# A change to a kernel

A Trainium2 kernel in raw Bass. Each change is traced through the code before it is run; then its result is given, and at the end why.

## The inputs

From the reference program:

~~~python
kernel_name = 'mk_xattn_ffn_d1_seqx_r8_0d5e2b'
~~~

The reference program's inputs, by name, type and shape:

~~~text
x: float32 [4, 256, 256]
ctx_512: float32 [4, 256, 64]
L0_xattn_W_k: float32 [64, 64]
L0_xattn_b_k: float32 [64]
L0_xattn_ln_gamma: float32 [256]
L0_xattn_ln_beta: float32 [256]
L0_ffn_router_w: float32 [32, 256]
L0_ffn_router_b: float32 [32]
L0_ffn_gate_w: float32 [32, 192, 256]
L0_ffn_up_w: float32 [32, 192, 256]
L0_ffn_down_w: float32 [32, 256, 192]
L0_ffn_shared_gate_w: float32 [192, 256]
L0_ffn_shared_up_w: float32 [192, 256]
L0_ffn_shared_down_w: float32 [256, 192]
~~~

## The kernel

This version passes the check below. Parts that the changes do not touch are left out, as marked.

~~~python
from contextlib import ExitStack
import concourse.bass as bass
from concourse import mybir
F32 = mybir.dt.float32
BF16 = mybir.dt.bfloat16
I32 = mybir.dt.int32
U32 = mybir.dt.uint32
ALU = mybir.AluOpType
ACT = mybir.ActivationFunctionType
AX = mybir.AxisListType
P = 128
B, S, H = 4, 256, 256
D = 64
NE, TOPK, I = 32, 4, 192
ROUTED_SCALE = 1.8
T = B * S
NT = T // P
TB = S // P
HALF = NT // 2
RSQRT_BITS = 0x5F3759DF
HC = H // P
GU = 2 * I
ROW = H + NE
PAIRS = NE // 2
HALF_ROWS = 64
SPILL_PAIRS = 15
OFTEN = 4
SPILL_SLOTS = 64
TILES = NE + SPILL_SLOTS // 2
SLOTS = 8
RING = 8
LEAD = 3
GROUP = 4
SHARED = NE
LATE = 20
I0, I1 = 128, 64
LN_EPS, SIM_EPS = 1e-5, 1e-6
SIM_SCALE = float(H) ** -0.5
def build(nc, x, ctxT, wkT, bk, gamma, beta, routerT, router_b, w_gu, w_da, w_db, out):
    es = ExitStack()
    with es:
        def sb(name, shape, dt=F32):
            return es.enter_context(nc.sbuf_tensor(name, shape, dt))
        def pb(name):
            return es.enter_context(nc.psum_tensor(name, [P, 512], F32))
        def sem(name):
            return es.enter_context(nc.semaphore(name))
        rows_d = nc.dram_tensor("rows_d", [T + P, ROW], F32, kind="Internal").ap()
        acc_d = [nc.dram_tensor(f"acc{n}_d", [T + P, H], F32, kind="Internal").ap() for n in range(2)]
        wgu = sb("wgu", [P, (NE + 1) * HC * GU])
        wda = sb("wda", [P, (NE + 1) * H])
        wdb = sb("wdb", [P, PAIRS + 1, H])
        SCRATCH = (NE - LATE) * HC * GU
        at = [0]
        def scratch(parts, words, dt=F32):
            a = wgu[0:parts, LATE * HC * GU + at[0]:LATE * HC * GU + at[0] + words]
            at[0] += words
            assert at[0] <= SCRATCH
            return a if dt == F32 else a.bitcast(dt)
# ... lines 60 to 74 left out
        NC = NT * TOPK
        oh = scratch(P, NC * NE // 2, BF16)
# ... lines 77 to 91 left out
        idx_pk = scratch(P, 2 * TILES).rearrange("p (v j) -> p v j", v=2)
        idx_a = scratch(P, TILES)
        idx_b = scratch(P, TILES)
        slot_e = scratch(P, SPILL_SLOTS)
        oh4 = oh.rearrange("p (k c e) -> p k c e", k=NT, c=TOPK)
        hits = prod.bitcast(BF16).rearrange("p (s e) -> p s e", s=SPILL_SLOTS)
        prod4 = prod.rearrange("p (k c e) -> p k c e", k=NT, c=TOPK)
        prod3 = prod.rearrange("p (n e) -> p n e", n=NC)
        eqj3 = eqj.rearrange("p (n j) -> p n j", n=NC)
        lists4 = lists.rearrange("p (n v j) -> p n v j", n=NC, v=2)
        eqr3 = eqr.rearrange("p (n r) -> p n r", n=NC)
        xres = sb("xres", [P, NT, H])
        xn = sb("xn", [P, NT, ROW])
        xnT = sb("xnT", [P, HC, T])
        rt_w = sb("rt_w", [P, HC, NE])
        rt_b = sb("rt_b", [1, NE])
# ... lines 108 to 111 left out
        iota_f = sb("iota_f", [P, P])
        iota_b = sb("iota_b", [P, P], BF16)
        pcol = sb("pcol", [P, 1])
        dummy = sb("dummy_row", [P, 1])
        tile_no = sb("tile_no", [P, NT, TOPK], BF16)
        mv = sb("mv", [P, NT, 2])
        rs = sb("rs", [P, NT])
# ... lines 119 to 123 left out
        w4 = sb("w4", [P, NT, TOPK])
        wsum = sb("wsum", [P, NT])
        idxf = sb("idxf", [P, NT, TOPK])
        idx = sb("idx", [P, TILES + 2 * LEAD], I32)
        slot_ei = sb("slot_ei", [P, SPILL_SLOTS], I32)
        spill_oh = sb("spill_oh", [P, SPILL_SLOTS // 2, NE], BF16)
        spills = sb("spills", [P, 1], I32)
        xg = [xn[:, u, :] for u in range(RING)]
        xgT = sb("xgT", [P, 2, HC, P])
        junk = sb("junk", [P, 2, NE])
        sg = sb("sg", [P, 2, I])
        h = sb("h", [P, 2 * I])
        hT = sb("hT", [P, 4 * P])
        y = sb("y", [P, 4, H])
        y_hi = sb("y_hi", [HALF_ROWS, 4, H])
        idx_hi = sb("idx_hi", [HALF_ROWS, SPILL_SLOTS // 2], I32)
        wcol = sb("wcol", [P, 2])
        landing = sb("landing", [P, NT, H])
        ps_x = [pb(f"ps_x{n}") for n in range(2)]
        ps_g = [pb(f"ps_g{n}") for n in range(2)]
        ps_h = [pb(f"ps_h{n}") for n in range(2)]
        ps_y = [pb(f"ps_y{n}") for n in range(2)]
        x_in = [sem(f"x_in{n}") for n in range(2)]
        ctx_in, affine_in, router_in = sem("ctx_in"), sem("affine_in"), sem("router_in")
        w_shared = sem("w_shared")
        w_group = [sem(f"w_group{n}") for n in range(NE // GROUP)]
        w_slot = [sem(f"w_slot{n}") for n in range(SLOTS)]
        dve_const, pool_const, zeroed = sem("dve_const"), sem("pool_const"), sem("zeroed")
        xn_ready = sem("xn_ready")
        xT_done, xT_copied = sem("xT_done"), sem("xT_copied")
        kvT_done, kv_done, kv_copied = sem("kvT_done"), sem("kv_done"), sem("kv_copied")
        oT_done, oT_copied = sem("oT_done"), sem("oT_copied")
        sim_done, sim_read, z_ready, exp_done = sem("sim_done"), sem("sim_read"), sem("z_ready"), sem("exp_done")
        x2_ready, logit_done, logit_copied = sem("x2_ready"), sem("logit_done"), sem("logit_copied")
        top_ready, wexp_done, w_ready, rows_in = sem("top_ready"), sem("wexp_done"), sem("w_ready"), sem("rows_in")
        oh_ready, rank_done = sem("oh_ready"), sem("rank_done")
        eqj_ready, tile_part, places_ready, idx_done = sem("eqj_ready"), sem("tile_part"), sem("places_ready"), sem("idx_done")
        idx_ready, spill_ready = sem("idx_ready"), sem("spill_ready")
        dve_step, pool_step = sem("dve_step"), sem("pool_step")
        s_gu, s_silu, s_mul, s_hT, s_hTc, s_dn, s_sum = (
            sem(n) for n in ("s_gu", "s_silu", "s_mul", "s_hT", "s_hTc", "s_dn", "s_sum"))
        r_xT, r_xTc, r_w, r_gu, r_silu, r_mul, r_hT, r_hTc, r_dn, r_y = (
            sem(n) for n in ("r_xT", "r_xTc", "r_w", "r_gu", "r_silu", "r_mul", "r_hT", "r_hTc", "r_dn", "r_y"))
        gathered = [sem(f"gathered{n}") for n in range(RING)]
        added = [sem(f"added{n}") for n in range(2)]
        acc_in, final, out_done = [sem(f"acc_in{n}") for n in range(4)], sem("final"), sem("out_done")
        def w_up(e, c):
            return wgu[:, (e * HC + c) * GU:(e * HC + c + 1) * GU]
        def w_up_all(e):
            return wgu[:, e * HC * GU:(e + 1) * HC * GU]
        def w_down0(e):
            return wda[:, e * H:(e + 1) * H]
        def w_down1(e):
            at = e % 2 * I1
            return wdb[at:at + I1, e // 2, :]
        def spill_down1(s, n):
            at = s % 2 * I1
            return wdb[at:at + I1, 2 * (s % SLOTS) + n, :]
# ... lines 182 to 190 left out
        def _(sp):
# ... lines 192 to 202 left out
            def load_group(g):
                a, b, done = g * GROUP, (g + 1) * GROUP, w_group[g]
                sp.dma_start(wgu[:, a * HC * GU:b * HC * GU], w_gu[:, a * HC * GU:b * HC * GU]).then_inc(done, 16)
                sp.dma_start(wda[:, a * H:b * H], w_da[:, a * H:b * H]).then_inc(done, 16)
                for t in range(2):
                    sp.dma_start(wdb[t * I1:(t + 1) * I1, a // 2:b // 2, :], by_pair[:, a // 2:b // 2, t, :]).then_inc(done, 16)
            sp.dma_start(w_up_all(SHARED), w_gu[:, SHARED * HC * GU:(SHARED + 1) * HC * GU]).then_inc(w_shared, 16)
            sp.dma_start(w_down0(SHARED), w_da[:, SHARED * H:(SHARED + 1) * H]).then_inc(w_shared, 16)
            sp.dma_start(w_down1(SHARED), w_db[:, SHARED * H:(SHARED + 1) * H]).then_inc(w_shared, 16)
            for g in range(LATE // GROUP):
                load_group(g)
                if g == 0:
                    sp.wait_ge(dve_const, 1)
                    zeros = y[:, :, :].rearrange("p u h -> p (u h)")
                    for acc in acc_d:
                        av = acc.rearrange("(p a) h -> p (a h)", p=P)
                        for n in range(3):
                            words = min(4 * H, 9 * H - n * 4 * H)
                            sp.dma_start(av[:, n * 4 * H:n * 4 * H + words], zeros[:, 0:words]).then_inc(zeroed, 16)
                    sp.dma_start(rows_d[T:T + P, :], zeros[:, 0:ROW]).then_inc(zeroed, 16)
            rv = rows_d[0:T, :].rearrange("(k p) h -> p k h", p=P)
            for n in range(2):
                sp.wait_ge(x2_ready, 4 * n + 4)
                sp.dma_start(rv[:, 4 * n:4 * n + 4, 0:H], xn[:, 4 * n:4 * n + 4, 0:H]).then_inc(rows_in, 16)
            sp.wait_ge(w_ready, 1)
            sp.dma_start(rv[:, :, H:ROW], xn[:, :, H:ROW]).then_inc(rows_in, 16)
            sp.wait_ge(idx_done, 1)
            sp.wait_ge(spill_ready, 1)
            for g in range(LATE // GROUP, NE // GROUP):
                sp.wait_ge(r_dn, 2 * (g - LATE // GROUP) + 2)
                load_group(g)
            def load_spill(s):
                slot = s % SLOTS
                sp.wait_ge(r_dn, 4 * slot + 4 if s < SLOTS else NE + s - SLOTS + 1)
                for n in range(2):
                    e = nc.sync.value_load(slot_ei[0:1, 2 * s + n:2 * s + n + 1], min_val=0, max_val=NE - 1)
                    sp.dma_start(w_up_all(4 * slot + 2 * n), w_gu[:, bass.ds(e * (HC * GU), HC * GU)]).then_inc(w_slot[slot], 16)
                    sp.dma_start(w_down0(4 * slot + 2 * n), w_da[:, bass.ds(e * H, H)]).then_inc(w_slot[slot], 16)
                    sp.dma_start(spill_down1(s, n), w_db[:, bass.ds(e * H, H)]).then_inc(w_slot[slot], 16)
            n_pairs = nc.sync.value_load(spills[0:1, 0:1], min_val=0, max_val=SPILL_PAIRS)
            def spill_loads(first, end):
                for q in range(first, end):
                    with sp.If(n_pairs > q):
                        load_spill(2 * q)
                        load_spill(2 * q + 1)
            spill_loads(0, OFTEN)
            with sp.If(n_pairs > OFTEN):
                spill_loads(OFTEN, SPILL_PAIRS)
            for b in range(2):
                sp.wait_ge(added[b], n_pairs * 32 + 16 * PAIRS)
            for u in range(RING):
                sp.wait_ge(gathered[u], ((n_pairs * 2 + (2 * (PAIRS + LEAD) + RING - 1 - u)) >> 3) * 16)
            av = [a[0:T, :].rearrange("(k p) h -> p k h", p=P) for a in acc_d]
            into = [xnT[:, :, :].rearrange("p c (k h) -> p (c k) h", h=H), landing[:, :, :]]
            for q in range(4):
                for n in range(2):
                    sp.dma_start(into[n][:, 2 * q:2 * q + 2, :], av[n][:, 2 * q:2 * q + 2, :]).then_inc(acc_in[q], 16)
            ov = out.rearrange("(k p) h -> p k h", p=P)
            for q in range(4):
                sp.wait_ge(final, q + 1)
                sp.dma_start(ov[:, 2 * q:2 * q + 2, :], xres[:, 2 * q:2 * q + 2, :]).then_inc(out_done, 16)
            sp.wait_ge(out_done, 64)
        @block.gpsimd
        def _(pool):
            g = nc.gpsimd
            g.memset(ident[:, :], 0.0).then_inc(pool_step, 1)
            g.memset(lower[:, :], 1.0).then_inc(pool_step, 1)
            g.memset(ones[:, :], 1.0)
            pool.wait_ge(pool_step, 2)
            g.affine_select(out=ident[:, :], in_=ident[:, :], compare_op=ALU.not_equal, fill=1.0,
                            base=0, pattern=[[-1, P]], channel_multiplier=1)
            g.affine_select(out=lower[:, :], in_=lower[:, :], compare_op=ALU.is_gt, fill=0.0,
                            base=0, pattern=[[1, P]], channel_multiplier=-1)
            g.iota(iota_f[:, :], pattern=[[1, P]], base=0, channel_multiplier=0, allow_small_or_imprecise_dtypes=True)
            g.iota(iota_b[:, :], pattern=[[1, P]], base=0, channel_multiplier=0, allow_small_or_imprecise_dtypes=True)
            g.iota(pcol[:, :], pattern=[[0, 1]], base=0, channel_multiplier=1, allow_small_or_imprecise_dtypes=True)
            g.iota(dummy[:, :], pattern=[[0, 1]], base=T + P, channel_multiplier=1, allow_small_or_imprecise_dtypes=True)
            g.iota(idx[:, TILES:TILES + 2 * LEAD], pattern=[[0, 2 * LEAD]], base=T, channel_multiplier=1)
            g.iota(tile_no[:, :, :], pattern=[[1, NT], [0, TOPK]], base=1, channel_multiplier=0,
                   allow_small_or_imprecise_dtypes=True).then_inc(pool_const, 1)
            pool.wait_ge(eqj_ready, 1)
            g.tensor_tensor(lists4[:, :, 1, :], eqj3, tile_no[:, :, :].rearrange("p k c -> p (k c)").unsqueeze(2)
                            .to_broadcast([P, NC, TILES]), ALU.mult).then_inc(tile_part, 1)
            def gather(j):
                g.indirect_dma_start(xg[j % RING], None, rows_d, bass.IndirectOffsetOnAxis(ap=idx[:, j:j + 1], axis=0)).then_inc(
                    gathered[j % RING], 16)
            def scatter(j):
                pool.wait_ge(r_y, j + 1)
                if j >= 2:
                    pool.wait_ge(added[j % 2], 16 * (j // 2))
                g.indirect_dma_start(acc_d[j % 2], bass.IndirectOffsetOnAxis(ap=idx[:, j:j + 1], axis=0), y[:, j % 4, :], None,
                                     compute_op=ALU.add).then_inc(added[j % 2], 16)
            def spill_scatter(j):
                s = j - NE
                pool.wait_ge(r_y, j + 1)
                pool.wait_ge(added[0], 16 * (PAIRS + s))
                g.indirect_dma_start(acc_d[0], bass.IndirectOffsetOnAxis(ap=idx[0:HALF_ROWS, j:j + 1], axis=0), y[0:HALF_ROWS, j % 4, :], None,
                                     compute_op=ALU.add).then_inc(added[0], 16)
                pool.wait_ge(added[1], 16 * (PAIRS + s))
                g.indirect_dma_start(acc_d[1], bass.IndirectOffsetOnAxis(ap=idx_hi[:, s:s + 1], axis=0), y_hi[:, j % 4, :], None,
                                     compute_op=ALU.add).then_inc(added[1], 16)
            def pair(m, add):
                add(2 * m)
                add(2 * m + 1)
                gather(2 * (m + LEAD))
                gather(2 * (m + LEAD) + 1)
            pool.wait_ge(zeroed, 16 * 7)
            pool.wait_ge(rows_in, 16 * 3)
            pool.wait_ge(idx_ready, 1)
            for j in range(2 * LEAD):
                gather(j)
            for m in range(PAIRS):
                pair(m, scatter)
            pool.wait_ge(spill_ready, 1)
            n_pairs = g.value_load(spills[0:1, 0:1], min_val=0, max_val=SPILL_PAIRS)
            def spill_pairs(first, end):
                for q in range(first, end):
                    with pool.If(n_pairs > q):
                        pair(PAIRS + q, spill_scatter)
            spill_pairs(0, OFTEN)
            with pool.If(n_pairs > OFTEN):
                spill_pairs(OFTEN, SPILL_PAIRS)
# ... lines 325 to 332 left out
            def copy_xT(n):
                k = n % NT
                act.wait_ge(xT_done, n + 1)
                a.activation(xnT[:, :, k * P:(k + 1) * P], ps_x[n % 2][:, 0:HC * P].rearrange("p (c t) -> p c t", c=HC),
                             ACT.Copy).then_inc(xT_copied, 1)
            def copy_outT(b):
                act.wait_ge(oT_done, b + 1)
                a.activation(outT[:, b * S:(b + 1) * S], ps_y[(b + 1) % 2][0:D, 0:S], ACT.Copy,
                             scale=SIM_SCALE).then_inc(oT_copied, 1)
# ... lines 342 to 366 left out
            def copy_rows_T(j):
                act.wait_ge(r_xT, j + 1)
                a.activation(xgT[:, j % 2, :, :], ps_x[j % 2][:, 0:HC * P].rearrange("p (c t) -> p c t", c=HC), ACT.Copy).then_inc(r_xTc, 1)
            def silu(j):
                act.wait_ge(r_gu, j + 1)
                if j >= 2:
                    act.wait_ge(r_mul, j - 1)
                a.activation(sg[:, j % 2, :], ps_g[j % 2][:, 0:I], ACT.Silu).then_inc(r_silu, 1)
            def pair(m):
                silu(2 * m)
                silu(2 * m + 1)
                act.wait_ge(r_hT, 2 * m + 1)
                a.activation(hT_first[0], ps_h[0][:, 0:P], ACT.Copy).then_inc(r_hTc, 1)
                copy_rows_T(2 * m + 2)
                act.wait_ge(r_hT, 2 * m + 2)
                a.activation(hT[:, P:3 * P], ps_h[1][:, 0:2 * P], ACT.Copy).then_inc(r_hTc, 1)
                copy_rows_T(2 * m + 3)
# ... lines 384 to 389 left out
            def spill_pairs(first, end):
                for q in range(first, end):
                    with act.If(n_pairs > q):
                        pair(PAIRS + q)
# ... lines 394 to 397 left out
        def _(pe):
            t = nc.tensor
            pe.wait_ge(ctx_in, 48)
            pe.wait_ge(dve_const, 2)
            for n in range(2):
                t.matmul(ps_h[n][0:D, :], wkT_s, ctxT_s[:, n * 512:(n + 1) * 512], start=True, stop=True).then_inc(kvT_done, 1)
            for k in range(NT):
                last = t.matmul(ps_y[0][:, k * D:(k + 1) * D], ctxT_s[:, k * P:(k + 1) * P], wkT_s, start=True, stop=True)
            last.then_inc(kv_done, 1)
            def transpose_x(n):
                k = n % NT
                if n < NT:
                    pe.wait_ge(xn_ready, n + 1)
                else:
                    pe.wait_ge(x2_ready, k + 1)
                if n >= 2:
                    pe.wait_ge(xT_copied, n - 1)
                for c in range(HC):
                    last = t.transpose(ps_x[n % 2][:, c * P:(c + 1) * P], xn[:, k, c * P:(c + 1) * P], ident[:, :])
                last.then_inc(xT_done, 1)
            def attend(b):
                pe.wait_ge(xT_copied, 2 * b + 2)
                pe.wait_ge(kv_copied, 3)
                if b >= 2:
                    pe.wait_ge(oT_copied, b - 1)
                for c in range(TB):
                    k = TB * b + c
                    last = t.matmul(ps_y[(b + 1) % 2][0:D, 0:S], kv[:, k * D:(k + 1) * D], xnT[:, c, b * S:(b + 1) * S],
                                    start=(c == 0), stop=(c == TB - 1))
                last.then_inc(oT_done, 1)
            def sim_bank(k):
                return (ps_g, ps_y)[k // HALF][k % HALF // 2][:, k % 2 * S:(k % 2 + 1) * S]
            def similarity(k):
                b = k // TB
                pe.wait_ge(oT_copied, b + 1 if k < HALF else B)
                t.matmul(sim_bank(k), outT[:, k * P:(k + 1) * P], kvT[:, b * S:(b + 1) * S],
                         start=True, stop=True).then_inc(sim_done, 1)
            def route(k):
                pe.wait_ge(xT_copied, NT + k + 1)
                if k == 0:
                    pe.wait_ge(router_in, 32)
                if k >= 2:
                    pe.wait_ge(logit_copied, k - 1)
                for c in range(HC):
                    t.matmul(ps_h[k % 2][:, 0:NE], xnT[:, c, k * P:(k + 1) * P], rt_w[:, c, :], start=(c == 0), stop=False)
                t.matmul(ps_h[k % 2][:, 0:NE], ones_row[:, :], rt_b[:, :], start=False, stop=True).then_inc(logit_done, 1)
# ... lines 444 to 461 left out
            def shared_up(s):
                if s == 0:
                    pe.wait_ge(sim_read, NT)
                if s >= 2:
                    pe.wait_ge(s_mul, s - 1)
                for c in range(HC):
                    last = t.matmul(ps_g[s % 2][:, 0:GU], xnT[:, c, s * P:(s + 1) * P], w_up(SHARED, c),
                                    start=(c == 0), stop=(c == HC - 1))
                last.then_inc(s_gu, 1)
            def shared_transpose(s):
                pe.wait_ge(s_mul, s + 1)
                pe.wait_ge(logit_copied, NT)
                t.transpose(ps_h[s % 2][:, 0:P], shared_h[s % 2][:, 0:I0], ident[:, :])
                t.transpose(ps_h[s % 2][0:I1, P:2 * P], shared_h[s % 2][:, I0:I], ident[:, :]).then_inc(s_hT, 1)
            def shared_down(s):
                pe.wait_ge(s_hTc, s + 1)
                if s >= 2:
                    pe.wait_ge(s_sum, s - 1)
                t.matmul(ps_y[s % 2][:, 0:H], shared_hT0[s % 2], w_down0(SHARED), start=True, stop=False)
                t.matmul(ps_y[s % 2][:, 0:H], shared_hT1[s % 2], w_down1(SHARED), start=False, stop=True).then_inc(s_dn, 1)
            def rank():
                pe.wait_ge(oh_ready, 1)
                pe.wait_ge(xT_copied, 2 * NT)
                for part, m in enumerate((lower, ones)):
                    for c in range(TOPK):
                        last = t.matmul(ps_x[0][:, part * NT * NE:(part + 1) * NT * NE], m[:, :], oh4[:, :, c, :],
                                        start=(c == 0), stop=(c == TOPK - 1))
                last.then_inc(rank_done, 1)
            def make_lists():
                pe.wait_ge(places_ready, 1)
                pe.wait_ge(tile_part, 1)
                for n in range(NC):
                    last = t.matmul(ps_x[1][:, 0:2 * TILES], eqr3[:, n, :], lists4[:, n, :, :], start=(n == 0), stop=(n == NC - 1))
                last.then_inc(idx_done, 1)
# ... lines 496 to 506 left out
            def rows_T(j):
                pe.wait_ge(gathered[j % RING], 16 * (j // RING + 1))
                if j >= 2:
                    pe.wait_ge(r_xTc, j - 1)
                for c in range(HC):
                    last = t.transpose(ps_x[j % 2][:, c * P:(c + 1) * P], xg[j % RING][:, c * P:(c + 1) * P], ident[:, :])
                last.then_inc(r_xT, 1)
            def up(j):
                pe.wait_ge(r_xTc, j + 1)
                if j >= 2:
                    pe.wait_ge(r_mul, j - 1)
                for c in range(HC):
                    last = t.matmul(ps_g[j % 2][:, 0:GU], xgT[:, j % 2, c, :], w_up(j, c), start=(c == 0), stop=(c == HC - 1))
                last.then_inc(r_gu, 1)
            def spill_up(j):
                s = j - NE
                slot = s % SLOTS
                pe.wait_ge(w_slot[slot], 96 * (s // SLOTS + 1))
                pe.wait_ge(r_xTc, j + 1)
                pe.wait_ge(r_mul, j - 1)
                for c in range(HC):
                    for n in range(2):
                        rows = slice(n * HALF_ROWS, (n + 1) * HALF_ROWS)
                        last = t.matmul(ps_g[j % 2][rows, 0:GU], xgT[:, j % 2, c, rows], w_up(4 * slot + 2 * n, c),
                                        start=(c == 0), stop=(c == HC - 1))
                last.then_inc(r_gu, 1)
            def down(m):
                for n in range(2):
                    j = 2 * m + n
                    pe.wait_ge(r_hTc, j + 1)
                    if m >= 1:
                        pe.wait_ge(r_y, j - 1)
                    t.matmul(ps_y[n][:, 0:H], hT_first[n], w_down0(j), start=True, stop=False)
                for n in range(2):
                    t.matmul(ps_y[n][:, 0:H], hT_rest[n], w_down1(2 * m + n), start=False, stop=True).then_inc(r_dn, 1)
# ... lines 542 to 555 left out
            def pair(m, spill):
                a, b = 2 * m, 2 * m + 1
                (spill_up if spill else up)(a)
                (spill_up if spill else up)(b)
                pe.wait_ge(r_mul, a + 1)
                t.transpose(ps_h[0][:, 0:P], h_first[0], ident[:, :]).then_inc(r_hT, 1)
                rows_T(a + 2)
                rows_T(b + 2)
                pe.wait_ge(r_mul, b + 1)
                t.transpose(ps_h[1][:, 0:P], h_first[1], ident[:, :])
                t.transpose(ps_h[1][:, P:2 * P], h[:, 2 * I0:2 * I], ident[:, :]).then_inc(r_hT, 1)
                (spill_down if spill else down)(m)
# ... lines 568 to 576 left out
            def spill_pairs(first, end):
                for q in range(first, end):
                    with pe.If(n_pairs > q):
                        pair(PAIRS + q, True)
# ... lines 581 to 584 left out
        def _(dve):
            v = nc.vector
            steps = [0]
            def step_of(ins):
                steps[0] += 1
                ins.then_inc(dve_step, 1)
                return steps[0]
            def link(ins):
                dve.wait_ge(dve_step, step_of(ins))
            v.memset(y[:, :, :], 0.0).then_inc(dve_const, 1)
            v.memset(ctxT_s[D:D + 1, :], 1.0).then_inc(dve_const, 1)
            v.memset(ones_row[:, :], 1.0)
            v.memset(pre[:, :, :], 0.0)
# ... lines 598 to 609 left out
            def variances(m, n):
                return m[:, n * HALF:(n + 1) * HALF, 1:2].rearrange("p k o -> p (k o)")
            def normalise(k, done):
                v.tensor_scalar(xn[:, k, 0:H], xres[:, k, :], mv[:, k, 0:1], rs[:, k:k + 1],
                                ALU.subtract, ALU.mult).then_inc(done, 1)
            for n in range(2):
                half = range(n * HALF, (n + 1) * HALF)
# ... lines 617 to 685 left out
            def shared_product(s):
                dve.wait_ge(s_silu, s + 1)
                v.tensor_tensor(shared_h[s % 2], ps_g[s % 2][:, I:GU], sg[:, s % 2, :], ALU.mult).then_inc(s_mul, 1)
            def shared_sum(s):
                dve.wait_ge(s_dn, s + 1)
                v.tensor_tensor(xres[:, s, :], ps_y[s % 2][:, 0:H], xres[:, s, :], ALU.add).then_inc(s_sum, 1)
            shared_product(0)
            dve.wait_ge(wexp_done, 1)
            link(v.tensor_reduce(wsum[:, :], w4[:, :, :], AX.X, ALU.add))
            link(v.reciprocal(wsum[:, :], wsum[:, :]))
            link(v.scalar_tensor_tensor(w4[:, :, :], w4[:, :, :], ROUTED_SCALE,
                                        wsum[:, :].unsqueeze(2).to_broadcast([P, NT, TOPK]), ALU.mult, ALU.mult))
            shared_product(1)
            dve.wait_ge(oh_ready, 1)
            link(v.tensor_tensor(prod3, oh.rearrange("p (n e) -> p n e", n=NC),
                                 w4[:, :, :].rearrange("p k c -> p (k c)").unsqueeze(2).to_broadcast([P, NC, NE]), ALU.mult))
            v.tensor_reduce(xn[:, :, H:ROW], prod4.rearrange("p k c e -> p k e c"), AX.X, ALU.add).then_inc(w_ready, 1)
            shared_sum(0)
            shared_product(2)
            shared_sum(1)
# ... lines 706 to 753 left out
            dve.wait_ge(idx_done, 1)
            link(v.tensor_copy(idx_pk[:, :, :], ps_x[1][:, 0:2 * TILES].rearrange("p (v j) -> p v j", v=2)))
            v.scalar_tensor_tensor(idx_a, idx_pk[:, 1, :], float(P), idx_pk[:, 0, :], ALU.mult, ALU.add)
            link(v.tensor_scalar(idx_b, idx_pk[:, 1, :], 0.0, dummy[:, :], ALU.is_equal, ALU.mult))
            v.scalar_tensor_tensor(idx[:, 0:TILES], idx_a, -float(P), idx_b, ALU.add, ALU.add).then_inc(idx_ready, 1)
            shared_sum(6)
            dve.wait_ge(idx_ready, 1)
            v.tensor_copy(idx_hi[:, :], idx[HALF_ROWS:P, NE:TILES])
            v.tensor_copy(slot_ei[:, :], slot_e[:, :])
            link(v.tensor_scalar(spills[:, :], pre[:, 1, 15 + NE:16 + NE], 3.0, None, ALU.add))
            by_half = slot_e.rearrange("p (s n) -> p s n", n=2)
            for n in range(2):
                rows = slice(n * HALF_ROWS, (n + 1) * HALF_ROWS)
                v.tensor_tensor(spill_oh[rows, :, :], iota_f[rows, 0:NE].unsqueeze(1).to_broadcast([HALF_ROWS, SPILL_SLOTS // 2, NE]),
                                by_half[rows, :, n:n + 1].to_broadcast([HALF_ROWS, SPILL_SLOTS // 2, NE]), ALU.is_equal)
            v.tensor_scalar(spills[:, :], spills[:, :], 2, None, ALU.arith_shift_right).then_inc(spill_ready, 1)
            shared_sum(7)
            def product(j):
                dve.wait_ge(r_silu, j + 1)
                n = j % 2
                v.tensor_tensor(h_first[n], ps_g[n][:, I:I + I0], sg[:, n, 0:I0], ALU.mult)
                v.tensor_tensor(h_rest[n], ps_g[n][:, I + I0:GU], sg[:, n, I0:I], ALU.mult).then_inc(r_mul, 1)
            def weighted(j, weight):
                dve.wait_ge(r_dn, j + 1)
                if j >= 4:
                    dve.wait_ge(added[j % 2], 16 * (j // 2) - 16)
                v.tensor_scalar(y[:, j % 4, :], ps_y[j % 2][:, 0:H], weight, None, ALU.mult).then_inc(r_y, 1)
            def spill_weighted(j):
                n, s = j % 2, j - NE
                dve.wait_ge(r_dn, j + 1)
                if s < 4:
                    dve.wait_ge(added[n], 16 * (j // 2) - 16)
                else:
                    for b in range(2):
                        dve.wait_ge(added[b], 16 * (PAIRS + s - 3))
                v.tensor_scalar(y[0:HALF_ROWS, j % 4, :], ps_y[n][0:HALF_ROWS, 0:H], wcol[0:HALF_ROWS, n:n + 1], None, ALU.mult)
                v.tensor_scalar(y_hi[:, j % 4, :], ps_y[n][HALF_ROWS:P, 0:H], wcol[HALF_ROWS:P, n:n + 1], None, ALU.mult).then_inc(r_y, 1)
            def spill_weight(j):
                n = j % 2
                v.scalar_tensor_tensor(junk[:, n, :], xg[j % RING][:, H:ROW], 1.0, spill_oh[:, j - NE, :], ALU.mult, ALU.mult,
                                       accum_out=wcol[:, n:n + 1]).then_inc(r_w, 1)
            dve.wait_ge(zeroed, 16 * 7)
            for m in range(PAIRS):
                product(2 * m)
                product(2 * m + 1)
                for n in range(2):
                    weighted(2 * m + n, xg[(2 * m + n) % RING][:, H + 2 * m + n:H + 2 * m + n + 1])
            dve.wait_ge(spill_ready, 1)
            n_pairs = v.value_load(spills[0:1, 0:1], min_val=0, max_val=SPILL_PAIRS)
            def spill_pairs(first, end):
                for q in range(first, end):
                    with dve.If(n_pairs > q):
                        m = PAIRS + q
                        product(2 * m)
                        product(2 * m + 1)
                        if q >= 1:
                            dve.wait_ge(r_y, 2 * m)
                        for n in range(2):
                            spill_weight(2 * m + n)
                        dve.wait_ge(r_w, 2 * q + 2)
                        for n in range(2):
                            spill_weighted(2 * m + n)
            spill_pairs(0, OFTEN)
            with dve.If(n_pairs > OFTEN):
                spill_pairs(OFTEN, SPILL_PAIRS)
            into = [xnT[:, :, :].rearrange("p c (k h) -> p (c k) h", h=H), landing[:, :, :]]
            for q in range(4):
                dve.wait_ge(acc_in[q], 32)
                part = xres[:, 2 * q:2 * q + 2, :]
                link(v.tensor_tensor(part, into[0][:, 2 * q:2 * q + 2, :], part, ALU.add))
                v.tensor_tensor(part, into[1][:, 2 * q:2 * q + 2, :], part, ALU.add).then_inc(final, 1)
def kernel(x, ctx_512, L0_xattn_W_k, L0_xattn_b_k, L0_xattn_ln_gamma, L0_xattn_ln_beta, L0_ffn_router_w,
           L0_ffn_router_b, L0_ffn_gate_w, L0_ffn_up_w, L0_ffn_down_w, L0_ffn_shared_gate_w,
           L0_ffn_shared_up_w, L0_ffn_shared_down_w):
    import numpy as np
    from concourse import bacc
    from concourse.bass_utils import run_bass_kernel_spmd
    def all_experts(routed, shared):
        return np.concatenate([np.asarray(routed), np.asarray(shared)[None]], axis=0)
    gate_up = np.concatenate([all_experts(L0_ffn_gate_w, L0_ffn_shared_gate_w),
                              all_experts(L0_ffn_up_w, L0_ffn_shared_up_w)], axis=1)
    down = all_experts(L0_ffn_down_w, L0_ffn_shared_down_w)
    arrays = {
        "x": np.asarray(x).reshape(T, H),
        "ctxT": np.asarray(ctx_512).transpose(2, 0, 1).reshape(D, T),
        "wkT": np.asarray(L0_xattn_W_k).T,
        "bk": np.asarray(L0_xattn_b_k).reshape(1, D),
        "gamma": np.asarray(L0_xattn_ln_gamma).reshape(1, S),
        "beta": np.asarray(L0_xattn_ln_beta).reshape(1, S),
        "routerT": np.asarray(L0_ffn_router_w).T.reshape(HC, P, NE).transpose(1, 0, 2),
        "router_b": np.asarray(L0_ffn_router_b).reshape(1, NE),
        "w_gu": gate_up.reshape(NE + 1, GU, HC, P).transpose(3, 0, 2, 1).reshape(P, -1),
        "w_da": down[:, :, :I0].transpose(2, 0, 1).reshape(I0, -1),
        "w_db": down[:, :, I0:].transpose(2, 0, 1).reshape(I1, -1),
    }
    arrays = {f"in_{n}": np.ascontiguousarray(a) for n, a in arrays.items()}
    nc = bacc.Bacc("TRN2", target_bir_lowering=False, num_devices=1)
    ins = [nc.dram_tensor(n, a.shape, mybir.dt.from_np(a.dtype), kind="ExternalInput").ap() for n, a in arrays.items()]
    out = nc.dram_tensor("out", (T, H), F32, kind="ExternalOutput").ap()
    build(nc, *ins, out)
    r = run_bass_kernel_spmd(nc, [arrays], core_ids=[0])
    return r.results[0]["out"].reshape(B, S, H)
~~~

## The check

Each version is built for the chip and then run in the instruction-level simulator with its race detector on. The run must end, and the outputs must be finite and agree with the reference within bounds. A version can fail by a data race, a semaphore race, a deadlock, NaN or inf, wrong values, a read of memory that it has not written, or a refusal by the build. The simulator fills memory that was never written with NaN and refuses most reads of bytes that still belong to an earlier tile. The race detector takes semaphore waits and drains, with what follows from them, as order. Queue order serves between TensorE's matmuls and transposes, except in the row-tile case below; on another engine it does not order a compute instruction's write after an earlier compute instruction's read, whatever the distance. It also counts as data races, when nothing orders them, two engines on one PSUM bank and 32-partition quadrant, reads included; two matmuls from different row tiles of one tiling mode into one bank and quadrant; and two Pool instructions in which different Q7 cores both read or both write the same 16 partitions, the cores being counted from each operand's start partition. A wait on an engine's compute instruction covers its earlier compute instructions. Most reads of SBUF or PSUM bytes last written under another tensor's name are refused, padding included.

## Change 1, to the kernel above

~~~diff
--- before.py
+++ after.py
@@ -20,7 +20,7 @@
 RSQRT_BITS = 0x5F3759DF
 HC = H // P
 GU = 2 * I
-ROW = H + NE
+ROUTES = T * TOPK
 PAIRS = NE // 2
 HALF_ROWS = 64
 SPILL_PAIRS = 15
@@ -45,8 +45,8 @@
             return es.enter_context(nc.psum_tensor(name, [P, 512], F32))
         def sem(name):
             return es.enter_context(nc.semaphore(name))
-        rows_d = nc.dram_tensor("rows_d", [T + P, ROW], F32, kind="Internal").ap()
-        acc_d = [nc.dram_tensor(f"acc{n}_d", [T + P, H], F32, kind="Internal").ap() for n in range(2)]
+        rows_d = nc.dram_tensor("rows_d", [T + P, H], F32, kind="Internal").ap()
+        y_d = nc.dram_tensor("y_d", [ROUTES + P, H], F32, kind="Internal").ap()
         wgu = sb("wgu", [P, (NE + 1) * HC * GU])
         wda = sb("wda", [P, (NE + 1) * H])
         wdb = sb("wdb", [P, PAIRS + 1, H])
@@ -101,7 +101,7 @@
         lists4 = lists.rearrange("p (n v j) -> p n v j", n=NC, v=2)
         eqr3 = eqr.rearrange("p (n r) -> p n r", n=NC)
         xres = sb("xres", [P, NT, H])
-        xn = sb("xn", [P, NT, ROW])
+        xn = sb("xn", [P, NT, H])
         xnT = sb("xnT", [P, HC, T])
         rt_w = sb("rt_w", [P, HC, NE])
         rt_b = sb("rt_b", [1, NE])
@@ -125,20 +125,17 @@
         wsum = sb("wsum", [P, NT])
         idxf = sb("idxf", [P, NT, TOPK])
         idx = sb("idx", [P, TILES + 2 * LEAD], I32)
+        to = sb("to", [P, TILES], I32)
+        from_k = sb("from_k", [P, TILES], I32)
         slot_ei = sb("slot_ei", [P, SPILL_SLOTS], I32)
-        spill_oh = sb("spill_oh", [P, SPILL_SLOTS // 2, NE], BF16)
         spills = sb("spills", [P, 1], I32)
         xg = [xn[:, u, :] for u in range(RING)]
         xgT = sb("xgT", [P, 2, HC, P])
-        junk = sb("junk", [P, 2, NE])
         sg = sb("sg", [P, 2, I])
         h = sb("h", [P, 2 * I])
         hT = sb("hT", [P, 4 * P])
         y = sb("y", [P, 4, H])
-        y_hi = sb("y_hi", [HALF_ROWS, 4, H])
-        idx_hi = sb("idx_hi", [HALF_ROWS, SPILL_SLOTS // 2], I32)
-        wcol = sb("wcol", [P, 2])
-        landing = sb("landing", [P, NT, H])
+        landing = wgu[:, 0:NC * H].rearrange("p (k c h) -> p k c h", k=NT, c=TOPK)
         ps_x = [pb(f"ps_x{n}") for n in range(2)]
         ps_g = [pb(f"ps_g{n}") for n in range(2)]
         ps_h = [pb(f"ps_h{n}") for n in range(2)]
@@ -155,18 +152,18 @@
         oT_done, oT_copied = sem("oT_done"), sem("oT_copied")
         sim_done, sim_read, z_ready, exp_done = sem("sim_done"), sem("sim_read"), sem("z_ready"), sem("exp_done")
         x2_ready, logit_done, logit_copied = sem("x2_ready"), sem("logit_done"), sem("logit_copied")
-        top_ready, wexp_done, w_ready, rows_in = sem("top_ready"), sem("wexp_done"), sem("w_ready"), sem("rows_in")
+        top_ready, wexp_done, rows_in = sem("top_ready"), sem("wexp_done"), sem("rows_in")
         oh_ready, rank_done = sem("oh_ready"), sem("rank_done")
         eqj_ready, tile_part, places_ready, idx_done = sem("eqj_ready"), sem("tile_part"), sem("places_ready"), sem("idx_done")
         idx_ready, spill_ready = sem("idx_ready"), sem("spill_ready")
         dve_step, pool_step = sem("dve_step"), sem("pool_step")
         s_gu, s_silu, s_mul, s_hT, s_hTc, s_dn, s_sum = (
             sem(n) for n in ("s_gu", "s_silu", "s_mul", "s_hT", "s_hTc", "s_dn", "s_sum"))
-        r_xT, r_xTc, r_w, r_gu, r_silu, r_mul, r_hT, r_hTc, r_dn, r_y = (
-            sem(n) for n in ("r_xT", "r_xTc", "r_w", "r_gu", "r_silu", "r_mul", "r_hT", "r_hTc", "r_dn", "r_y"))
+        r_xT, r_xTc, r_gu, r_silu, r_mul, r_hT, r_hTc, r_dn, r_y = (
+            sem(n) for n in ("r_xT", "r_xTc", "r_gu", "r_silu", "r_mul", "r_hT", "r_hTc", "r_dn", "r_y"))
         gathered = [sem(f"gathered{n}") for n in range(RING)]
-        added = [sem(f"added{n}") for n in range(2)]
-        acc_in, final, out_done = [sem(f"acc_in{n}") for n in range(4)], sem("final"), sem("out_done")
+        scattered = [sem(f"scattered{n}") for n in range(4)]
+        y_in, final, out_done = [sem(f"y_in{n}") for n in range(NT)], sem("final"), sem("out_done")
         def w_up(e, c):
             return wgu[:, (e * HC + c) * GU:(e * HC + c + 1) * GU]
         def w_up_all(e):
@@ -213,19 +210,11 @@
                 load_group(g)
                 if g == 0:
                     sp.wait_ge(dve_const, 1)
-                    zeros = y[:, :, :].rearrange("p u h -> p (u h)")
-                    for acc in acc_d:
-                        av = acc.rearrange("(p a) h -> p (a h)", p=P)
-                        for n in range(3):
-                            words = min(4 * H, 9 * H - n * 4 * H)
-                            sp.dma_start(av[:, n * 4 * H:n * 4 * H + words], zeros[:, 0:words]).then_inc(zeroed, 16)
-                    sp.dma_start(rows_d[T:T + P, :], zeros[:, 0:ROW]).then_inc(zeroed, 16)
+                    sp.dma_start(rows_d[T:T + P, :], y[:, 0, :]).then_inc(zeroed, 16)
             rv = rows_d[0:T, :].rearrange("(k p) h -> p k h", p=P)
             for n in range(2):
                 sp.wait_ge(x2_ready, 4 * n + 4)
-                sp.dma_start(rv[:, 4 * n:4 * n + 4, 0:H], xn[:, 4 * n:4 * n + 4, 0:H]).then_inc(rows_in, 16)
-            sp.wait_ge(w_ready, 1)
-            sp.dma_start(rv[:, :, H:ROW], xn[:, :, H:ROW]).then_inc(rows_in, 16)
+                sp.dma_start(rv[:, 4 * n:4 * n + 4, :], xn[:, 4 * n:4 * n + 4, :]).then_inc(rows_in, 16)
             sp.wait_ge(idx_done, 1)
             sp.wait_ge(spill_ready, 1)
             for g in range(LATE // GROUP, NE // GROUP):
@@ -248,18 +237,16 @@
             spill_loads(0, OFTEN)
             with sp.If(n_pairs > OFTEN):
                 spill_loads(OFTEN, SPILL_PAIRS)
-            for b in range(2):
-                sp.wait_ge(added[b], n_pairs * 32 + 16 * PAIRS)
+            for u in range(4):
+                sp.wait_ge(scattered[u], ((n_pairs * 2 + (2 * PAIRS + 3 - u)) >> 2) * 16)
+            yv = y_d[0:ROUTES, :].rearrange("(k c p) h -> p k c h", p=P, c=TOPK)
+            for k in range(NT):
+                sp.dma_start(landing[:, k, :, :], yv[:, k, :, :]).then_inc(y_in[k], 16)
             for u in range(RING):
                 sp.wait_ge(gathered[u], ((n_pairs * 2 + (2 * (PAIRS + LEAD) + RING - 1 - u)) >> 3) * 16)
-            av = [a[0:T, :].rearrange("(k p) h -> p k h", p=P) for a in acc_d]
-            into = [xnT[:, :, :].rearrange("p c (k h) -> p (c k) h", h=H), landing[:, :, :]]
-            for q in range(4):
-                for n in range(2):
-                    sp.dma_start(into[n][:, 2 * q:2 * q + 2, :], av[n][:, 2 * q:2 * q + 2, :]).then_inc(acc_in[q], 16)
             ov = out.rearrange("(k p) h -> p k h", p=P)
             for q in range(4):
-                sp.wait_ge(final, q + 1)
+                sp.wait_ge(final, 2 * q + 2)
                 sp.dma_start(ov[:, 2 * q:2 * q + 2, :], xres[:, 2 * q:2 * q + 2, :]).then_inc(out_done, 16)
             sp.wait_ge(out_done, 64)
         @block.gpsimd
@@ -276,9 +263,9 @@
             g.iota(iota_f[:, :], pattern=[[1, P]], base=0, channel_multiplier=0, allow_small_or_imprecise_dtypes=True)
             g.iota(iota_b[:, :], pattern=[[1, P]], base=0, channel_multiplier=0, allow_small_or_imprecise_dtypes=True)
             g.iota(pcol[:, :], pattern=[[0, 1]], base=0, channel_multiplier=1, allow_small_or_imprecise_dtypes=True)
-            g.iota(dummy[:, :], pattern=[[0, 1]], base=T + P, channel_multiplier=1, allow_small_or_imprecise_dtypes=True)
+            g.iota(dummy[:, :], pattern=[[0, 1]], base=ROUTES + P, channel_multiplier=1, allow_small_or_imprecise_dtypes=True)
             g.iota(idx[:, TILES:TILES + 2 * LEAD], pattern=[[0, 2 * LEAD]], base=T, channel_multiplier=1)
-            g.iota(tile_no[:, :, :], pattern=[[1, NT], [0, TOPK]], base=1, channel_multiplier=0,
+            g.iota(tile_no[:, :, :], pattern=[[TOPK, NT], [1, TOPK]], base=1, channel_multiplier=0,
                    allow_small_or_imprecise_dtypes=True).then_inc(pool_const, 1)
             pool.wait_ge(eqj_ready, 1)
             g.tensor_tensor(lists4[:, :, 1, :], eqj3, tile_no[:, :, :].rearrange("p k c -> p (k c)").unsqueeze(2)
@@ -288,37 +275,26 @@
                     gathered[j % RING], 16)
             def scatter(j):
                 pool.wait_ge(r_y, j + 1)
-                if j >= 2:
-                    pool.wait_ge(added[j % 2], 16 * (j // 2))
-                g.indirect_dma_start(acc_d[j % 2], bass.IndirectOffsetOnAxis(ap=idx[:, j:j + 1], axis=0), y[:, j % 4, :], None,
-                                     compute_op=ALU.add).then_inc(added[j % 2], 16)
-            def spill_scatter(j):
-                s = j - NE
-                pool.wait_ge(r_y, j + 1)
-                pool.wait_ge(added[0], 16 * (PAIRS + s))
-                g.indirect_dma_start(acc_d[0], bass.IndirectOffsetOnAxis(ap=idx[0:HALF_ROWS, j:j + 1], axis=0), y[0:HALF_ROWS, j % 4, :], None,
-                                     compute_op=ALU.add).then_inc(added[0], 16)
-                pool.wait_ge(added[1], 16 * (PAIRS + s))
-                g.indirect_dma_start(acc_d[1], bass.IndirectOffsetOnAxis(ap=idx_hi[:, s:s + 1], axis=0), y_hi[:, j % 4, :], None,
-                                     compute_op=ALU.add).then_inc(added[1], 16)
-            def pair(m, add):
-                add(2 * m)
-                add(2 * m + 1)
+                g.indirect_dma_start(y_d, bass.IndirectOffsetOnAxis(ap=to[:, j:j + 1], axis=0), y[:, j % 4, :], None).then_inc(
+                    scattered[j % 4], 16)
+            def pair(m):
+                scatter(2 * m)
+                scatter(2 * m + 1)
                 gather(2 * (m + LEAD))
                 gather(2 * (m + LEAD) + 1)
-            pool.wait_ge(zeroed, 16 * 7)
-            pool.wait_ge(rows_in, 16 * 3)
+            pool.wait_ge(zeroed, 16)
+            pool.wait_ge(rows_in, 16 * 2)
             pool.wait_ge(idx_ready, 1)
             for j in range(2 * LEAD):
                 gather(j)
             for m in range(PAIRS):
-                pair(m, scatter)
+                pair(m)
             pool.wait_ge(spill_ready, 1)
             n_pairs = g.value_load(spills[0:1, 0:1], min_val=0, max_val=SPILL_PAIRS)
             def spill_pairs(first, end):
                 for q in range(first, end):
                     with pool.If(n_pairs > q):
-                        pair(PAIRS + q, spill_scatter)
+                        pair(PAIRS + q)
             spill_pairs(0, OFTEN)
             with pool.If(n_pairs > OFTEN):
                 spill_pairs(OFTEN, SPILL_PAIRS)
@@ -610,7 +586,7 @@
             def variances(m, n):
                 return m[:, n * HALF:(n + 1) * HALF, 1:2].rearrange("p k o -> p (k o)")
             def normalise(k, done):
-                v.tensor_scalar(xn[:, k, 0:H], xres[:, k, :], mv[:, k, 0:1], rs[:, k:k + 1],
+                v.tensor_scalar(xn[:, k, :], xres[:, k, :], mv[:, k, 0:1], rs[:, k:k + 1],
                                 ALU.subtract, ALU.mult).then_inc(done, 1)
             for n in range(2):
                 half = range(n * HALF, (n + 1) * HALF)
@@ -696,10 +672,6 @@
             link(v.scalar_tensor_tensor(w4[:, :, :], w4[:, :, :], ROUTED_SCALE,
                                         wsum[:, :].unsqueeze(2).to_broadcast([P, NT, TOPK]), ALU.mult, ALU.mult))
             shared_product(1)
-            dve.wait_ge(oh_ready, 1)
-            link(v.tensor_tensor(prod3, oh.rearrange("p (n e) -> p n e", n=NC),
-                                 w4[:, :, :].rearrange("p k c -> p (k c)").unsqueeze(2).to_broadcast([P, NC, NE]), ALU.mult))
-            v.tensor_reduce(xn[:, :, H:ROW], prod4.rearrange("p k c e -> p k e c"), AX.X, ALU.add).then_inc(w_ready, 1)
             shared_sum(0)
             shared_product(2)
             shared_sum(1)
@@ -755,17 +727,12 @@
             link(v.tensor_copy(idx_pk[:, :, :], ps_x[1][:, 0:2 * TILES].rearrange("p (v j) -> p v j", v=2)))
             v.scalar_tensor_tensor(idx_a, idx_pk[:, 1, :], float(P), idx_pk[:, 0, :], ALU.mult, ALU.add)
             link(v.tensor_scalar(idx_b, idx_pk[:, 1, :], 0.0, dummy[:, :], ALU.is_equal, ALU.mult))
-            v.scalar_tensor_tensor(idx[:, 0:TILES], idx_a, -float(P), idx_b, ALU.add, ALU.add).then_inc(idx_ready, 1)
+            link(v.scalar_tensor_tensor(to[:, :], idx_a, -float(P), idx_b, ALU.add, ALU.add))
+            link(v.tensor_scalar(from_k[:, :], to[:, :], 9, 7, ALU.arith_shift_right, ALU.arith_shift_left))
+            v.scalar_tensor_tensor(idx[:, 0:TILES], to[:, :], P - 1, from_k[:, :], ALU.bitwise_and, ALU.bitwise_or).then_inc(idx_ready, 1)
             shared_sum(6)
-            dve.wait_ge(idx_ready, 1)
-            v.tensor_copy(idx_hi[:, :], idx[HALF_ROWS:P, NE:TILES])
             v.tensor_copy(slot_ei[:, :], slot_e[:, :])
             link(v.tensor_scalar(spills[:, :], pre[:, 1, 15 + NE:16 + NE], 3.0, None, ALU.add))
-            by_half = slot_e.rearrange("p (s n) -> p s n", n=2)
-            for n in range(2):
-                rows = slice(n * HALF_ROWS, (n + 1) * HALF_ROWS)
-                v.tensor_tensor(spill_oh[rows, :, :], iota_f[rows, 0:NE].unsqueeze(1).to_broadcast([HALF_ROWS, SPILL_SLOTS // 2, NE]),
-                                by_half[rows, :, n:n + 1].to_broadcast([HALF_ROWS, SPILL_SLOTS // 2, NE]), ALU.is_equal)
             v.tensor_scalar(spills[:, :], spills[:, :], 2, None, ALU.arith_shift_right).then_inc(spill_ready, 1)
             shared_sum(7)
             def product(j):
@@ -773,55 +740,43 @@
                 n = j % 2
                 v.tensor_tensor(h_first[n], ps_g[n][:, I:I + I0], sg[:, n, 0:I0], ALU.mult)
                 v.tensor_tensor(h_rest[n], ps_g[n][:, I + I0:GU], sg[:, n, I0:I], ALU.mult).then_inc(r_mul, 1)
-            def weighted(j, weight):
+            def evict(j):
                 dve.wait_ge(r_dn, j + 1)
                 if j >= 4:
-                    dve.wait_ge(added[j % 2], 16 * (j // 2) - 16)
-                v.tensor_scalar(y[:, j % 4, :], ps_y[j % 2][:, 0:H], weight, None, ALU.mult).then_inc(r_y, 1)
-            def spill_weighted(j):
-                n, s = j % 2, j - NE
-                dve.wait_ge(r_dn, j + 1)
-                if s < 4:
-                    dve.wait_ge(added[n], 16 * (j // 2) - 16)
-                else:
-                    for b in range(2):
-                        dve.wait_ge(added[b], 16 * (PAIRS + s - 3))
-                v.tensor_scalar(y[0:HALF_ROWS, j % 4, :], ps_y[n][0:HALF_ROWS, 0:H], wcol[0:HALF_ROWS, n:n + 1], None, ALU.mult)
-                v.tensor_scalar(y_hi[:, j % 4, :], ps_y[n][HALF_ROWS:P, 0:H], wcol[HALF_ROWS:P, n:n + 1], None, ALU.mult).then_inc(r_y, 1)
-            def spill_weight(j):
-                n = j % 2
-                v.scalar_tensor_tensor(junk[:, n, :], xg[j % RING][:, H:ROW], 1.0, spill_oh[:, j - NE, :], ALU.mult, ALU.mult,
-                                       accum_out=wcol[:, n:n + 1]).then_inc(r_w, 1)
-            dve.wait_ge(zeroed, 16 * 7)
-            for m in range(PAIRS):
+                    dve.wait_ge(scattered[j % 4], 16 * (j // 4))
+                v.tensor_copy(y[:, j % 4, :], ps_y[j % 2][:, 0:H]).then_inc(r_y, 1)
+            def pair(m):
                 product(2 * m)
                 product(2 * m + 1)
-                for n in range(2):
-                    weighted(2 * m + n, xg[(2 * m + n) % RING][:, H + 2 * m + n:H + 2 * m + n + 1])
+                evict(2 * m)
+                evict(2 * m + 1)
+            dve.wait_ge(zeroed, 16)
+            for m in range(PAIRS):
+                pair(m)
             dve.wait_ge(spill_ready, 1)
             n_pairs = v.value_load(spills[0:1, 0:1], min_val=0, max_val=SPILL_PAIRS)
             def spill_pairs(first, end):
                 for q in range(first, end):
                     with dve.If(n_pairs > q):
-                        m = PAIRS + q
-                        product(2 * m)
-                        product(2 * m + 1)
-                        if q >= 1:
-                            dve.wait_ge(r_y, 2 * m)
-                        for n in range(2):
-                            spill_weight(2 * m + n)
-                        dve.wait_ge(r_w, 2 * q + 2)
-                        for n in range(2):
-                            spill_weighted(2 * m + n)
+                        pair(PAIRS + q)
             spill_pairs(0, OFTEN)
             with dve.If(n_pairs > OFTEN):
                 spill_pairs(OFTEN, SPILL_PAIRS)
-            into = [xnT[:, :, :].rearrange("p c (k h) -> p (c k) h", h=H), landing[:, :, :]]
-            for q in range(4):
-                dve.wait_ge(acc_in[q], 32)
-                part = xres[:, 2 * q:2 * q + 2, :]
-                link(v.tensor_tensor(part, into[0][:, 2 * q:2 * q + 2, :], part, ALU.add))
-                v.tensor_tensor(part, into[1][:, 2 * q:2 * q + 2, :], part, ALU.add).then_inc(final, 1)
+            def add_route(k, c):
+                ins = v.scalar_tensor_tensor(xres[:, k, :], landing[:, k, c, :], w4[:, k, c:c + 1], xres[:, k, :], ALU.mult, ALU.add)
+                return ins
+            added = {}
+            for q in range(NT // 2):
+                for c in range(TOPK):
+                    for k in (2 * q, 2 * q + 1):
+                        if c == 0:
+                            dve.wait_ge(y_in[k], 16)
+                        else:
+                            dve.wait_ge(dve_step, added[k])
+                        if c < TOPK - 1:
+                            added[k] = step_of(add_route(k, c))
+                        else:
+                            add_route(k, c).then_inc(final, 1)
 def kernel(x, ctx_512, L0_xattn_W_k, L0_xattn_b_k, L0_xattn_ln_gamma, L0_xattn_ln_beta, L0_ffn_router_w,
            L0_ffn_router_b, L0_ffn_gate_w, L0_ffn_up_w, L0_ffn_down_w, L0_ffn_shared_gate_w,
            L0_ffn_shared_up_w, L0_ffn_shared_down_w):
~~~

### Trace

1. The diff in order.
   - `ROUTES = T * TOPK` = 4096 replaces `ROW`. `rows_d` shrinks to H columns. `y_d` [4224, 256] replaces the two accumulators.
   - `xn` shrinks. `to` and `from_k` are added; `spill_oh`, `junk`, `y_hi`, `idx_hi`, `wcol` go. `landing` becomes a view of `wgu`.
   - `scattered` (4) and `y_in` (8) replace `added` and `acc_in`; `w_ready` and `r_w` go.
   - SP: one zeroing DMA, two row stores, waits on `scattered`, eight landing loads, `final` counted by two.
   - Pool: new `dummy` base and `tile_no` pattern, a plain scatter without `added` waits, counts 16 and 32 for `zeroed` and `rows_in`.
   - DVE: no weight table, index arithmetic into `to`, `from_k`, `idx`; `evict` is a copy; the final sum weights each route.

2. Index arithmetic. `pattern=[[TOPK, NT], [1, TOPK]], base=1` gives 4k+c+1, from 1 to 32, exact in BF16. For a filled slot, if part 0 of the lists is the token's place p (its writer is left out), `idx_a` = 128(4k+c+1)+p and `to` = 128(4k+c)+p. For k=7, c=3, p=127 this is 4095. `from_k` = (`to`>>9)<<7 = 128k; `to & 127 | from_k` = 128k+p. An empty slot has `idx_a`=0 and `idx_b` = 4224+p, so `to` = 4096+p. Then 4096>>9 = 8, 8<<7 = 1024, and `idx` = 1024+p. All are in bounds (4224 rows and 1152 rows). The values are right.

3. Are the integer operations legal? `tensor_scalar` with an integer shift already serves `spills`. The new `scalar_tensor_tensor` has an immediate 127 with `bitwise_and` and `bitwise_or` on I32. The Trainium skill's page on DVE scalar operands says an immediate in bit-vector mode is a raw pattern and that AND and OR are exact. How the builder encodes the integer immediate of this form is not shown; some doubt stays, without a finding. `link` orders `to` before `from_k` and `from_k` before `idx`.

4. Does Pool see `to`? It waits for `idx_ready`, set by an instruction behind the linked write of `to`. Closed.

5. Removed DVE waits. `slot_ei` reads `slot_e` after several links later than its left-out writer, and a wait covers earlier DVE instructions. `oh_ready` gated only the removed product; PE still has its own wait in `rank()`. The scratch reads end before `spill_ready`, which SP awaits before loading the late groups.

6. Row table. `rows_d[T:T + P, :]` comes from `y[:, 0, :]` after `dve_const` 1, the memset of y. `zeroed` reaches 16. The two stores bring `rows_in` to 32. Gathers wait for both. The transposes reading `xn` precede `make_lists` on PE, so `idx_done` and `idx_ready` release `xn`. Every gathered row is written.

7. Ring for y. Evict 4 waits for `scattered[0]` >= 16, its first scatter. Evict 18 waits for `scattered[2]` >= 64, for scatters 2, 6, 10, 14. Evict 31 waits for `scattered[3]` >= 112, for seven scatters. Scatter j+4 needs evict j+4, which awaited scatter j, so one semaphore never has two of these in flight. Closed.

8. End counts. With n pairs, 32+2n tiles run. For n=0 every u gives (35-u)>>2 = 8, so 128. For n=1, u=0 and u=1 give 9, and u=2 and u=3 give 8: right for 34 tiles. The `gathered` formula is unchanged.

9. `landing` takes NC*H = 8192 words of `wgu`, experts 0 to 10. Scratch starts at word 15360. SP waits for all scatters, hence `r_y`, hence `r_dn`, behind every matmul and the weight waits in front of it. No race there. Each route has one filled slot if the lists cover all routes, so the load finds its rows written; `y_d` rows 4096 and up are never loaded.

10. Final sum. `add_route(k, 0)` waits for `y_in[k]`; later c wait on that k's own step. The two c=3 adds of q bring `final` to 2q+2. `w4` was scaled and linked earlier, and c matches the route number. The shared sums are behind the same chain. Closed.

11. Evict reads all 128 partitions of `ps_y[j % 2]` after `r_dn`. `down` waits for `r_y` >= j-1 before reuse. `spill_down` is left out, but one `r_y` increment per tile still stands. SBUF use falls.

12. What orders two scatters? Scatter 0 writes `y_d` at `to[:, 0]`, scatter 1 at `to[:, 1]`. Between them stands only `pool.wait_ge(r_y, j + 1)`, a wait on DVE's copy. The old `pool.wait_ge(added[j % 2], 16 * (j // 2))` kept each accumulator to one scatter at a time and is gone. Scatter 4 is held until scatter 0 has landed, but 1, 2 and 3 have no wait on 0.

13. Do their rows meet? Filled rows are distinct, since a (token, choice) is one route. Empty slots are not: in tile 0 partition p goes to row 4096+p, and in tile 1 an empty partition p goes to the same row. The 4096 routes over 32 experts average 128 each, so unless the draw is exactly even, some expert tiles fall short and leave high partitions empty. Spill halves of 64 rows leave more. Two short tiles within four of each other both write row 4096+127.

14. Might the queue order them? The Trainium skill's DMA page states that two DMAs through the same engine are not ordered, and only the completion semaphore gives order. Both scatters are in flight on Pool's queue with different semaphores, `scattered[0]` and `scattered[1]`. Evict 1 needs `r_dn` and no earlier scatter, so no order arrives through `r_y`.

15. Is the overlap harmless? For the output it is: `yv` covers rows 0 to 4095. The check, however, counts unordered DRAM writes whether or not anything reads them. If it took the whole destination `y_d` per scatter, the pair would also conflict. Only a detector blind to the indirect side would let it by, and that is not settled by the code.

16. Weighing. Values, counts, waits at the end and reuse of `wgu` hold. The bitwise immediate is a small build risk. The one access without order is the write of dummy rows by scatters in flight together, expected from the first nearby pair of short tiles. The forecast is a data race in `y_d`, with a pass possible if indirect destinations are not compared.

Verdict before the run: it fails with a data race (chance of passing: 45 in 100).

### Result

The version failed with a data race.

~~~text
RaceCondition: Single-core race (core 0)
WRITE(y_d) without proper synchronization with prior op WRITE(y_d) that updates scattered2 to 16, but this WRITE only waited on scattered2 >= 0. Both are SDMA packets (numbered per (queue, engine) ring, over the whole run, in the order their producers registered them): prior is packet #10 on SWDGE queue 0 (qPoolDynamic) engine 14; current is packet #14 on SWDGE queue 0 (qPoolDynamic) engine 14: same ring (engine 14), but no packet from #10 up to (not including) #14 carries DMB or WB, and a bit on the later packet itself orders nothing before it. Remedy: DMB or WB on the earlier packet (or one  [cut]
Prior Instruction I-1569 :  PL DMACopy out=[dt.float32@y_d_set:[[256, 4224], [1, 256]]] in=[dt.float32@y_set+512:[[1024, 128], [1, 256]], dt.int32@to_set+2:[[64, 128], [1, 1]], R[Pool_last_index_1567]] queue=qPoolDynamic mode=Copy oob_is_err=True cce_op=AluOpType.bypass single_packet=False ant_dge_precooked=False  update:S[scattered2]+=16
Current Instruction I-1583 :  PL DMACopy out=[dt.float32@y_d_set:[[256, 4224], [1, 256]]] in=[dt.float32@y_set:[[1024, 128], [1, 256]], dt.int32@to_set+4:[[64, 128], [1, 1]], R[Pool_last_index_1581]] queue=qPoolDynamic mode=Copy oob_is_err=True cce_op=AluOpType.bypass single_packet=False ant_dge_precooked=False  update:S[scattered0]+=16
~~~

## Trying a fix

Steps 12 and 13 found this: I-1569 is scatter 2 (`scattered2`), I-1583 is scatter 4 (`to+4`), whose writes meet in dummy rows of `y_d`. Each of the four scatters that can be in flight needs its own dummy block. The message's remedy is cut.

~~~diff
--- before.py
+++ after.py
@@ -47,5 +47,5 @@
             return es.enter_context(nc.semaphore(name))
         rows_d = nc.dram_tensor("rows_d", [T + P, H], F32, kind="Internal").ap()
-        y_d = nc.dram_tensor("y_d", [ROUTES + P, H], F32, kind="Internal").ap()
+        y_d = nc.dram_tensor("y_d", [ROUTES + 4 * P, H], F32, kind="Internal").ap()
         wgu = sb("wgu", [P, (NE + 1) * HC * GU])
         wda = sb("wda", [P, (NE + 1) * H])
@@ -113,5 +113,5 @@
         iota_b = sb("iota_b", [P, P], BF16)
         pcol = sb("pcol", [P, 1])
-        dummy = sb("dummy_row", [P, 1])
+        dummy = sb("dummy_row", [P, TILES // 4, 4])
         tile_no = sb("tile_no", [P, NT, TOPK], BF16)
         mv = sb("mv", [P, NT, 2])
@@ -264,5 +264,6 @@
             g.iota(iota_b[:, :], pattern=[[1, P]], base=0, channel_multiplier=0, allow_small_or_imprecise_dtypes=True)
             g.iota(pcol[:, :], pattern=[[0, 1]], base=0, channel_multiplier=1, allow_small_or_imprecise_dtypes=True)
-            g.iota(dummy[:, :], pattern=[[0, 1]], base=ROUTES + P, channel_multiplier=1, allow_small_or_imprecise_dtypes=True)
+            g.iota(dummy[:, :, :], pattern=[[0, TILES // 4], [P, 4]], base=ROUTES + P, channel_multiplier=1,
+                   allow_small_or_imprecise_dtypes=True)
             g.iota(idx[:, TILES:TILES + 2 * LEAD], pattern=[[0, 2 * LEAD]], base=T, channel_multiplier=1)
             g.iota(tile_no[:, :, :], pattern=[[TOPK, NT], [1, TOPK]], base=1, channel_multiplier=0,
@@ -727,5 +728,6 @@
             link(v.tensor_copy(idx_pk[:, :, :], ps_x[1][:, 0:2 * TILES].rearrange("p (v j) -> p v j", v=2)))
             v.scalar_tensor_tensor(idx_a, idx_pk[:, 1, :], float(P), idx_pk[:, 0, :], ALU.mult, ALU.add)
-            link(v.tensor_scalar(idx_b, idx_pk[:, 1, :], 0.0, dummy[:, :], ALU.is_equal, ALU.mult))
+            link(v.scalar_tensor_tensor(idx_b, idx_pk[:, 1, :], 0.0, dummy[:, :, :].rearrange("p a b -> p (a b)"),
+                                        ALU.is_equal, ALU.mult))
             link(v.scalar_tensor_tensor(to[:, :], idx_a, -float(P), idx_b, ALU.add, ALU.add))
             link(v.tensor_scalar(from_k[:, :], to[:, :], 9, 7, ALU.arith_shift_right, ALU.arith_shift_left))
~~~

Tile j sends empty slots to 4096 + 128(j%4) + p, at most 4607, inside the 4608 rows; the shift by 9 still gives 1024 + p for the gather. Scatters within four no longer meet, and scatter j+4 follows scatter j through `scattered` and `r_y`. The table adds 252 bytes per partition. Risks are a left-out use of `dummy`, a detector that compares whole destinations, and a hidden fault in the final loads. That scatters 0 and 1 went unreported suggests rows are compared. Chance of passing: 86 in 100.

The patched version passed the check.

The pass confirms that four spare blocks chosen by j%4 end the overlap, with the waits unchanged. It also bears out the forecast's reading that rows are compared, and `TILES // 4` by 4 matches the tiles' order. The patched version was not run on a chip. The patch cures the fault, adds no wait and gives up no overlap, only 384 more rows of `y_d` and 252 bytes per partition. A Pool wait for the previous scatter would likewise serve, at the cost of overlap.

## Why change 1 failed

The rule that decides the case is that one ring does not order a write after an earlier write; it stands in the message and on the Trainium skill's DMA page. Before the change the `added` waits kept each accumulator to one scatter at a time, so shared spare rows did no harm.

On a chip the output would be unharmed: these are plain 1024-byte row writes, and `yv` loads only rows 0 to 4095.

The trace in hindsight. The forecast was right, and by the true cause. Steps 12 to 14 decided it, and they hold: for scatters 2 and 4 no wait on the earlier one, shared spare rows from 4096, and no order from the queue. The result settles step 15's doubt: indirect destinations are compared. The patched version's scatters pass with the same waits and still one `y_d`, so the comparison goes by rows. It also builds and runs the bitwise immediate of step 3. Steps 2, 5 and 6 rested partly on left-out lines, and step 13's short tiles on a likely draw.

To carry over. When accumulating scatters become plain ones and lose their mutual waits, check that all indices of scatters in flight together are distinct, the spare rows for empty places included.
